# A change to a kernel

A Trainium2 kernel in raw Bass for eight cores. Each change is traced through the code before it is run; then its result is given, and at the end why.

## The inputs

From the reference program:

~~~python
kernel_name = 'mk_flamingo_gated_d1_seqx_r4_c58f4e'
~~~

The reference program's inputs, by name, type and shape, before any split over the cores:

~~~text
x: float32 [4, 1024, 256]
ctx_1024: float32 [4, 77, 256]
mask_BxS2_ff1: float32 [4, 77]
g_xattn: float32 [1]
g_ffn: float32 [1]
L0_xattn_wq: float32 [256, 256]
L0_xattn_wk: float32 [256, 256]
L0_xattn_wv: float32 [256, 256]
L0_xattn_ln_gamma: float32 [256]
L0_xattn_ln_beta: float32 [256]
L0_xattn_dense_w: float32 [256, 256]
L0_xattn_dense_b: float32 [256]
L0_ffn_wqkv: float32 [2, 256, 1536]
L0_ffn_q_scale: float32 [2, 64]
L0_ffn_k_scale: float32 [2, 64]
L0_ffn_wo: float32 [2, 512, 256]
L0_ffn_ln_g: float32 [2, 256]
L0_ffn_ln_b: float32 [2, 256]
L0_ffn_w1: float32 [2, 256, 1364]
L0_ffn_b1: float32 [2, 1364]
L0_ffn_w2: float32 [2, 682, 256]
L0_ffn_b2: float32 [2, 256]
~~~

## The kernel

This version passes the check below. Parts that the changes do not touch are left out, as marked.

~~~python
from contextlib import ExitStack
import numpy as np
import concourse.bass as bass
from concourse import mybir
from concourse.alu_op_type import AluOpType as ALU
ACT = mybir.ActivationFunctionType
AX = mybir.AxisListType
F32 = mybir.dt.float32
BF16 = mybir.dt.bfloat16
F32R = mybir.dt.float32r
P = 128
D = 256
DC = D // P
NB, S = 4, 1024
CTX = 77
LAYERS = 2
EPS5, EPS6 = 1e-5, 1e-6
XH, XD = 16, 16
XHC = P // XD
KVC = P + XHC
ROWS_OF_HEAD = S * XD // D
QT = S // P
H, HD = 8, 64
INNER = H * HD
HP = H // 2
HID = 682
MC = 114
NM = -(-HID // MC)
MW = [MC] * (NM - 1) + [HID - MC * (NM - 1)]
AW = DC * 3 * INNER + HP * D
MASKED = -1e30
NCORES = 8
T = 6
OWN = T - 1
FIRST_OUT = OWN * P
SECOND_AT = S - T * P
XHN = T * P // ROWS_OF_HEAD
GROUPS = ((1, 2), (3, 4, 5))
GMAX = max(len(g) for g in GROUPS)
NG = len(GROUPS)
XG = QT // 2
W1_PIECES = 4
YG = 2
NYG = T // YG
# ... lines 45 to 67 left out
def block_diagonal():
    f = np.arange(P)[:, None] // XD
    c = np.concatenate([np.arange(P) // XD, np.arange(XHC)])[None, :]
    return np.repeat((f == c).astype(np.float32)[:, None, :], DC, 1)
ROW = {"gamma": 0, "beta": D, "dense_b": 2 * D, "gates": 3 * D}
ROW["b2"] = ROW["gates"] + 2
ROW["qk_scale"] = ROW["b2"] + LAYERS * D
ROW_W = ROW["qk_scale"] + LAYERS * 2 * HD
COL = {"q_gamma": 0, "q_beta": DC, "mask": 2 * DC, "halo": 2 * DC + 1, "ln": 2 * DC + 2}
COL["b1"] = COL["ln"] + LAYERS * 2 * DC
COL_W = COL["b1"] + LAYERS * 2 * NM
def program(nc, ctx_in, x_seq, x_own, xw_in, dw, rows_in, cols_in, kv_rows_in, wqkv, wo, w1, w2,
            tables_in, masks_in, blocks_in, ident_in, out):
    ctx = ExitStack()
    with ctx:
# ... lines 83 to 89 left out
        def sem(name):
            return ctx.enter_context(nc.semaphore(name))
        def sems(names):
            return [sem(n) for n in names.split()]
# ... lines 94 to 106 left out
        def attn_views(w):
            return (w[:, 0:DC * 3 * INNER].rearrange("p (c n) -> p c n", c=DC),
                    w[:, DC * 3 * INNER:AW].rearrange("p (c n) -> p c n", c=HP))
        def w1_view(w):
            return w[:, :].rearrange("p (c n) -> p c n", c=DC)
# ... lines 112 to 116 left out
        XW = T * P + 2
# ... lines 118 to 137 left out
        NMAX = GMAX * P
# ... lines 139 to 153 left out
        ps = [ctx.enter_context(nc.psum_tensor(f"ps{i}", [P, 512], F32)) for i in range(8)]
# ... lines 155 to 179 left out
        NORM_TILES = {"lnx": (XG, 2), "lnq": (XG, 2), "lno": (YG, NYG), "lnf": (YG, NYG)}
# ... lines 181 to 202 left out
        halo_normed, ones_set, x1_gated = sems("halo_normed ones_set x1_gated")
        hT_ps, hT_ready, hTlo_ready, v_proj, k_proj, q_proj, v_ready = sems(
            "hT_ps hT_ready hTlo_ready v_proj k_proj q_proj v_ready")
        k_squared, k_summed, k_clipped, k_inverted = sems("k_squared k_summed k_clipped k_inverted")
        q_squared, q_summed, q_clipped, q_inverted = sems("q_squared q_summed q_clipped q_inverted")
        q_prod, khat_ready, k_prod, qT_ps, kT_ps, q_hi, q_lo, k_hi, k_lo = sems(
            "q_prod khat_ready k_prod qT_ps kT_ps q_hi q_lo k_hi k_lo")
        mask_ready, scored, maxed, exped, pT_ps, pTA_ready, pTB_ready, pv_done = sems(
            "mask_ready scored maxed exped pT_ps pTA_ready pTB_ready pv_done")
# ... lines 212 to 218 left out
        HALF_SPLIT = ((0, 0), (0, 1), (1, 0))
        def f32(ap):
            return ap.bitcast(F32)
        def attn_parts():
            return [tuple(w[:, :, i * INNER:(i + 1) * INNER] for w in (wqkv_in, *wqkv_s)) for i in range(3)]\
                + [(wo_in, *wo_s)]
        def kv_before(l, t):
            return t if l == 0 else T + t - 1
        def q_before(l, t):
            return l * OWN + t - 1
        def first_tile(l):
            return 0 if l == 0 else 1
        def row(name, width, at=0, parts=P):
            return rows[0:parts, ROW[name] + at:ROW[name] + at + width]
        def col(name, at=0, width=1, parts=P):
            return cols[0:parts, COL[name] + at:COL[name] + at + width]
        def inputs_ready(l, t):
            return t + 1 if l == 0 else T + OWN * (l - 1) + t
        def k_bank(t):
            return ps[5] if t else ps[0]
        def kT_bank(t):
            return ps[5] if t else ps[2]
        def v_bank(t):
            return ps[6] if t else ps[1]
        def linv_bank(t):
            return ps[4] if t + 1 < T else ps[5]
        def xT_bank(k, i):
            return ps[(0, 6)[k] + i]
        def queries_bank(k, i):
            return ps[(2, 6)[k] + i]
        def xqT_bank(k, i):
            return ps[(0, 2)[k] + i]
        def y_bank(t):
            return ps[(0, 1, 2, 3, 7, 4)[t]][:, 0:D]
        def group_width(g):
            return len(GROUPS[g]) * P
        def hnT_bank(g, c):
            return ps[6][:, c * group_width(g):(c + 1) * group_width(g)] if g == 0 else ps[5 - c][:, 0:group_width(g)]
        def hidden_bank(g, m, part):
            if g == 0:
                return ps[(5, 4, 0, 1, 2, 3)[m]][:, part * group_width(g):(part + 1) * group_width(g)]
            return ps[2 * (m % 2) + part][:, 0:group_width(g)]
        def output_bank(t):
            return ps[{1: 7, 2: 6, 3: 7, 4: 0, 5: 1}[t]][:, 0:D]
        def value_slot(l, t):
            return t if l == 0 else max(t - 1, 0)
        def head_of(a, i):
            return 4 * a + 2 * (i % 2) + i // 2
        def score_of(a, i):
            return ps[2 * a + i // 2][:, i % 2 * D:(i % 2 + 1) * D]
        @block.sync
        def _(sp):
            x_view = x_seq.rearrange("(w p) d -> p w d", p=P)
            sp.dma_start(xq[:, 0:XG, :], x_view[:, 0:XG, :]).then_inc(d_xq[0], 16)
            sp.dma_start(ident[:, :], ident_in).then_inc(d_ctx, 16)
            sp.dma_start(ctx_sb[:, :], ctx_in).then_inc(d_ctx, 16)
            sp.dma_start(xw[:, :, :], xw_in).then_inc(d_xw, 16)
            sp.dma_start(xq[:, XG:QT, :], x_view[:, XG:QT, :]).then_inc(d_xq[1], 16)
            sp.dma_start(cols[:, :], cols_in).then_inc(d_cols, 16)
            sp.dma_start(kv_rows[:, :, :], kv_rows_in.partition_broadcast(CTX)).then_inc(d_rows, 16)
            sp.dma_start(rows[:, :], rows_in.partition_broadcast(P)).then_inc(d_rows, 16)
            sp.dma_start(blocks[:, :, :], blocks_in).then_inc(d_blocks, 16)
            sp.dma_start(dw_sb[:, :, :], dw.rearrange("(c p) n -> p c n", p=P)).then_inc(d_dense, 16)
            sp.dma_start(state[:, :, :], x_own.rearrange("(w p) d -> p w d", p=P)).then_inc(d_own, 16)
            def load_qkv_weights(l):
                sp.dma_start(wqkv_in, wqkv[l].rearrange("(c p) n -> p c n", p=P)).then_inc(d_attn_w, 16)
            def load_output_weights(l):
                sp.dma_start(wo_in, wo[l].rearrange("(c p) n -> p c n", p=P)).then_inc(d_output_w, 16)
            def load_ffn_weights(l):
                sp.dma_start(w1_in, w1[l].rearrange("(c p) n -> p c n", p=P)).then_inc(d_ffn_w, 16)
                sp.dma_start(w2_in[0:MC, 0:NM - 1, :], w2[l][0:MC * (NM - 1), :].rearrange("(m p) n -> p m n", p=MC))\
                  .then_inc(d_ffn_w, 16)
                sp.dma_start(w2_in[0:MW[-1], NM - 1, :], w2[l][MC * (NM - 1):HID, :]).then_inc(d_ffn_w, 16)
            def load_shifted(l, t):
                half = slice(P, D)
                sp.wait_ge(x_attn, q_before(l, t) + 1)
                if l:
                    sp.wait_ge(hn_ready, q_before(l - 1, t) + 1)
                sp.dma_start(shifted[1:P - 1, t, :], state[0:P - 2, t, half]).then_inc(d_shifted[t], 16)
                sp.dma_start(shifted[P - 1:P, t, :], state[P - 2:P - 1, t, half]).then_inc(d_shifted[t], 16)
                sp.dma_start(shifted[0:1, t, :], state[P - 1:P, t - 1, half]).then_inc(d_shifted[t], 16)
            load_qkv_weights(0)
            load_output_weights(0)
            sp.dma_start(tab[:, 0, :, :, :, :], tables_in).then_inc(d_tab, 16)
            load_ffn_weights(0)
            for l in range(LAYERS):
                for t in range(1, T):
                    load_shifted(l, t)
                    if t == T - 3 and l + 1 < LAYERS:
                        sp.wait_ge(q_proj, q_before(l, T - 1) + 1)
                        load_qkv_weights(l + 1)
                if l + 1 < LAYERS:
                    load_output_weights(l + 1)
                    sp.wait_ge(x_ready, T + OWN * (l + 1))
                    load_ffn_weights(l + 1)
            out_view = out.rearrange("(w p) d -> p w d", p=P)
            for t in range(1, T):
                sp.wait_ge(summed_out, t)
                sp.dma_start(out_view[:, t - 1, :], x1[:, t, :]).then_inc(d_out, 16)
            sp.wait_ge(d_out, 16 * OWN)
        @block.gpsimd
        def _(pool):
# ... lines 321 to 325 left out
            def inverse_std(t, k, done):
                pool.wait_ge(ve_done[t], k + 1)
                pool.tensor_tensor(rs_of[t, k][:, :], ve_of[t, k][:, :], minus_half[:, 0:NORM_TILES[t][0]], ALU.pow)\
                    .then_inc(done, 1)
# ... lines 330 to 344 left out
            def split_attn(l, which):
                for i in which:
                    loaded, hi, lo = attn_parts()[i]
                    pool.wait_ge(attn_hi, 4 * l + i + 1)
                    pool.tensor_tensor(lo, loaded, f32(hi), ALU.subtract).then_inc(attn_lo_pool, 1)
# ... lines 350 to 355 left out
            def invert_norms(t, n, half, clipped, inverted):
                c = slice(half * H, half * H + H)
                pool.wait_ge(clipped, n + 1)
                pool.tensor_tensor(rn[:, t % 2, c], ssum[:, c], minus_half[:, 0:H], ALU.pow).then_inc(inverted, 1)
            def invert_k(l, t):
                invert_norms(t, kv_before(l, t), 0, k_clipped, k_inverted)
            def invert_q(l, t):
                invert_norms(t, q_before(l, t), 1, q_clipped, q_inverted)
            def rotate_keys(l, t):
                n = kv_before(l, t)
                pool.wait_ge(khat_ready, n + 1)
                pool.wait_ge(kT_ps, n)
                src = khat[:, :].rearrange("p (h d) -> p h d", h=H)
                pool.tensor_tensor(rot[:, 1, 0, :].rearrange("p (h d) -> p h d", h=H), src,
                                   tab[:, l, t:t + 1, 1, 0, :].to_broadcast((P, H, HD)), ALU.mult)
                dst = rot[:, 1, 1, :].rearrange("p (h a e) -> p h a e", h=H, a=2)
                src = khat[:, :].rearrange("p (h a e) -> p h a e", h=H, a=2)
                for a in range(2):
                    ins = pool.tensor_tensor(
                        dst[:, :, 1 - a, :], src[:, :, a, :],
                        tab[:, l, t:t + 1, 1, 1, a * 32:a * 32 + 32].to_broadcast((P, H, 32)), ALU.mult)
                ins.then_inc(k_prod, 1)
            def split_w1(l, piece, pieces):
                width = DC * 2 * HID // pieces
                part = slice(piece * width, (piece + 1) * width)
                pool.wait_ge(d_ffn_w, (l + 1) * 16 * 3)
                pool.tensor_tensor(w1_hi[:, part], w1_flat[:, part], ones[:, 0:1].to_broadcast((P, width)), ALU.mult)\
                    .then_inc(w1_rounded, 1)
                pool.wait_ge(w1_rounded, l * pieces + piece + 1)
                pool.tensor_tensor(w1_lo[:, part], w1_flat[:, part], f32(w1_hi[:, part]), ALU.subtract)\
                    .then_inc(w1_split, 1)
            def split_w2(l):
                parts = ((slice(0, MC), slice(0, NM - 1)), (slice(0, MW[-1]), slice(NM - 1, NM)))
                for r, m in parts:
                    width = (m.stop - m.start) * D
                    pool.tensor_tensor(w2_s[0][r, m, :].rearrange("p m n -> p (m n)"),
                                       w2_in[r, m, :].rearrange("p m n -> p (m n)"),
                                       ones[r, 0:1].to_broadcast((r.stop, width)), ALU.mult).then_inc(w2_rounded, 1)
                for i, (r, m) in enumerate(parts):
                    pool.wait_ge(w2_rounded, 2 * l + i + 1)
                    pool.tensor_tensor(w2_s[1][r, m, :], w2_in[r, m, :], f32(w2_s[0][r, m, :]),
                                       ALU.subtract).then_inc(w2_split, 1)
            def group_rstd(l, g):
                n = len(GROUPS[g])
                pool.wait_ge(ffn_var, l * NG + g + 1)
                pool.tensor_tensor(frs[:, 0:n], fve[:, 0:n], minus_half[:, 0:n], ALU.pow).then_inc(ffn_rstd, 1)
            def split_hnT(l, g):
                pool.wait_ge(hnT_hi, (l * NG + g) * DC + 1)
                pool.tensor_tensor(hnTl[:, 0, 0:group_width(g)], hnT[:, 0, 0:group_width(g)],
                                   f32(hnTh[:, 0, 0:group_width(g)]), ALU.subtract).then_inc(hnT_lo0, 1)
            def add_b2(l, g):
                for t in GROUPS[g]:
                    pool.wait_ge(hn_ready, q_before(l, t) + 1)
                    if t + 1 < T:
                        pool.wait_ge(d_shifted[t + 1], (l + 1) * 48)
                    pool.tensor_tensor(state[:, t, :], state[:, t, :], row("b2", D, l * D), ALU.add).then_inc(b2_added, 1)
            def split_hid(l, g):
                width = len(GROUPS[g]) * P
                for m in range(NM):
                    pool.wait_ge(hid_hi, (l * NG + g) * NM + m + 1)
                    pool.tensor_tensor(hidl[0:MW[m], m, 0:width], hid[0:MW[m], m, 0:width],
                                       f32(hidh[0:MW[m], m, 0:width]), ALU.subtract).then_inc(hid_lo, 1)
            invert_k(0, 0)
            rstd_and_shift("lnf", 2)
            invert_k(0, 1)
            split_attn(0, (3,))
            pool.wait_ge(ones_set, 1)
            pool.wait_ge(tab_ready, LAYERS)
            for l in range(LAYERS):
                for t in range(1, T):
                    if t == T - 1:
                        group_rstd(l, 0)
                    if t > 1 or l:
                        invert_k(l, t)
                    rotate_keys(l, t)
                    invert_q(l, t)
                    if l and t == 1:
                        split_attn(l, (3,))
                    if t in (2, 3):
                        split_w1(l, 2 * t - 4, W1_PIECES)
                        split_w1(l, 2 * t - 3, W1_PIECES)
                    if t == 4:
                        split_w2(l)
                split_hnT(l, 0)
                add_b2(l, 0)
                split_hid(l, 0)
                group_rstd(l, 1)
                split_hnT(l, 1)
                if l + 1 < LAYERS:
                    split_attn(l + 1, (2,))
                    split_hid(l, 1)
                    add_b2(l, 1)
                else:
                    add_b2(l, 1)
                    split_hid(l, 1)
        @block.scalar
        def _(act):
            act.wait_ge(ctxT_ps, 1)
            act.activation(ctxT[:, :, 0:CTX], ps[5][:, 0:D].rearrange("p (c t) -> p c t", c=DC)[:, :, 0:CTX],
                           ACT.Copy).then_inc(ctxT_ready, 1)
            def normalise(t, k, src, dst):
                for j in range(NORM_TILES[t][0]):
                    act.wait_ge(rs_done[t], k + 1)
                    act.activation(dst(j), src(j), ACT.Identity, bias=nm_of[t, k][:, j:j + 1],
                                   scale=rs_of[t, k][:, j:j + 1]).then_inc(normed[t], 1)
# ... lines 461 to 466 left out
            def q_in(k):
                normalise("lnq", k, lambda j: queries_bank(k, j // 2)[:, (j % 2) * D:(j % 2 + 1) * D], lambda j: qn[:, j, :])
# ... lines 469 to 511 left out
            def copy_hT(l, t):
                act.wait_ge(hT_ps, kv_before(l, t) + 1)
                act.activation(xT[:, 0, :, 1 + t * P:1 + (t + 1) * P], ps[6][:, 0:D].rearrange("p (c t) -> p c t", c=DC),
                               ACT.Copy).then_inc(hT_ready, 1)
            def square_k(l, t):
                n = kv_before(l, t)
                act.wait_ge(k_summed, n)
                act.wait_ge(k_proj, n + 1)
                act.activation(sq[:, 0, :], k_bank(t)[:, :], ACT.Square).then_inc(k_squared, 1)
            def square_q(l, t):
# ... lines 522 to 524 left out
                act.activation(sq[:, 1, :], ps[4][:, :], ACT.Square).then_inc(q_squared, 1)
            def copy_v(l, t):
                act.wait_ge(v_proj, kv_before(l, t) + 1)
                act.activation(values[:, value_slot(l, t), :], v_bank(t)[:, :], ACT.Copy).then_inc(v_ready, 1)
            def round_q(l, t):
                act.wait_ge(qT_ps, q_before(l, t) + 1)
                act.activation(qS[:, 0, :, :], ps[4][:, :].rearrange("p (h t) -> p h t", h=HP), ACT.Copy).then_inc(q_hi, 1)
            def round_k(l, t):
                act.wait_ge(kT_ps, kv_before(l, t) + 1)
                act.activation(kH[:, :, t, :], kT_bank(t)[:, :].rearrange("p (h t) -> p h t", h=HP), ACT.Copy)\
                   .then_inc(k_hi, 1)
            def exps(l, t, a):
                n = q_before(l, t)
                for i in range(4):
                    h = head_of(a, i)
                    act.wait_ge(maxed, 8 * n + 4 * a + i + 1)
                    act.activation(probs[:, a, i, :], probs[:, a, i, :], ACT.Exp, scale=-1.0,
                                   bias=minus_max[:, t % 2, h:h + 1], accum_out=lsum[:, t % 2, h:h + 1]).then_inc(exped, 1)
            def copy_pT(l, t, a):
                n = q_before(l, t)
                act.wait_ge(pT_ps, 2 * n + a + 1)
                act.wait_ge(pv_done, 2 * n)
                for i in range(2):
                    ins = act.activation(pT[:, a, 2 * i:2 * i + 2, :, :],
                                         ps[2 * a + i][:, :].rearrange("p (h b q) -> p h b q", h=2, b=2), ACT.Copy)
                ins.then_inc((pTA_ready, pTB_ready)[a], 1)
            def copy_o(l, t):
                n = q_before(l, t)
                act.wait_ge(pv_done, 2 * n + 2)
                act.wait_ge(on_ready, n)
                act.activation(oraw[:, :, :], ps[7][:, :].rearrange("p (h t) -> p h t", h=HP), ACT.Copy).then_inc(o_copied, 1)
            def step(l, t):
                if t > 1:
                    copy_o(l, t - 1)
                exps(l, t, 0)
                square_k(l, t + 1)
                exps(l, t, 1)
                copy_pT(l, t, 0)
                copy_pT(l, t, 1)
                square_q(l, t + 1)
                if t + 2 < T:
                    copy_hT(l, t + 2)
                round_q(l, t + 1)
                round_k(l, t + 1)
                if t + 2 < T:
                    copy_v(l, t + 2)
            def copy_hnT(l, g):
                act.wait_ge(expanded, (l * NG + g) * 2 * NM)
                for c in range(DC):
                    act.wait_ge(hnT_ps, (l * NG + g) * DC + (DC if g == 0 else c + 1))
                    act.activation(hnT[:, c, 0:group_width(g)], hnT_bank(g, c), ACT.Identity,
                                   bias=col("ln", l * 2 * DC + DC + c), scale=col("ln", l * 2 * DC + c)).then_inc(hnT_ready, 1)
            def gelu(l, g, m):
                act.wait_ge(expanded, (l * NG + g) * 2 * NM + 2 * m + (2 if g == 0 else 1))
                act.wait_ge(hid_ready, (l * NG + g) * NM + (m - 1 if m else 0))
                act.activation(gel[0:MW[m], m % 2, 0:group_width(g)], hidden_bank(g, m, 0)[0:MW[m]], ACT.Gelu,
                               bias=col("b1", l * 2 * NM + NM + m, parts=MW[m])).then_inc(gelu_ready, 1)
            act.preload_act_table_set("natural_log_exp_and_others")
            inner_input(0)
            copy_hT(0, 0)
            copy_hT(0, 1)
            act.wait_ge(y_centred, T)
            square_k(0, 0)
            inner_input(1)
            for l in range(LAYERS):
                if l:
                    act.preload_act_table_set("natural_log_exp_and_others")
                square_k(l, 1)
                if l == 0:
                    inner_input(2)
                    copy_v(l, 0)
                copy_v(l, 1)
                if l == 0:
                    round_k(l, 0)
                square_q(l, 1)
                if l == 0:
                    copy_hT(l, 2)
                round_q(l, 1)
                round_k(l, 1)
                copy_v(l, 2)
                for t in range(1, T - 1):
                    step(l, t)
                copy_o(l, T - 2)
                copy_hnT(l, 0)
                exps(l, T - 1, 0)
                exps(l, T - 1, 1)
                copy_pT(l, T - 1, 0)
                copy_pT(l, T - 1, 1)
                act.preload_act_table_set("gelu_and_others")
                act.wait_ge(pv_done, 2 * q_before(l, T - 1) + 1)
                gelu(l, 0, 0)
                copy_o(l, T - 1)
                for m in range(1, NM):
                    gelu(l, 0, m)
                if l + 1 < LAYERS:
                    round_attn(l + 1)
                copy_hnT(l, 1)
                for m in range(NM):
                    gelu(l, 1, m)
                    if l + 1 < LAYERS:
                        if m == 2:
                            copy_hT(l + 1, 1)
                        if m == 3:
                            round_output(l + 1)
                        if m == 4:
                            copy_hT(l + 1, 2)
        @block.tensor
        def _(pe):
# ... lines 633 to 709 left out
            transposes_q(1)
            key_values()
            pe.wait_ge(key_values_ready, 1)
            attend(0)
            attend(1)
            transposes_att()
            dense()
            def transpose_h(l, t, after, count):
                pe.wait_ge(x_ready, inputs_ready(l, t))
                if count:
                    pe.wait_ge(after, count)
                for c in range(DC):
                    mm = pe.transpose(ps[6][:, c * P:(c + 1) * P], state[:, t, c * P:(c + 1) * P], ident[:, :])
                mm.then_inc(hT_ps, 1)
            def project(l, t, i, bank, done):
                pe.wait_ge(hTlo_ready, kv_before(l, t) + 1)
                for c in range(DC):
                    at = t * P + 1 - c
                    for n, (a, b) in enumerate(HALF_SPLIT):
                        mm = pe.matmul(bank[:, :], xT[:, a, c, at:at + P], wqkv_s[b][:, c, i * INNER:(i + 1) * INNER],
                                       start=(c == n == 0), stop=(c == DC - 1 and n == 2))
                mm.then_inc(done, 1)
            def project_q(l, t):
                project(l, t, 0, ps[4], q_proj)
            def project_k(l, t):
                project(l, t, 1, k_bank(t), k_proj)
            def project_v(l, t):
                project(l, t, 2, v_bank(t), v_proj)
            def transpose_rotated(l, i, bank, done):
                for hp in range(HP):
                    for a in range(2):
                        mm = pe.matmul(bank[:, hp * P:(hp + 1) * P], rot[:, i, a, hp * P:(hp + 1) * P],
                                       ident[:, :], start=(a == 0), stop=(a == 1), is_transpose=True)
                mm.then_inc(done, 1)
            def transpose_q(l, t):
                pe.wait_ge(q_prod, q_before(l, t) + 1)
                pe.wait_ge(q_squared, q_before(l, t) + 1)
                transpose_rotated(l, 0, ps[4], qT_ps)
            def transpose_k(l, t):
                pe.wait_ge(k_prod, kv_before(l, t) + 1)
                transpose_rotated(l, 1, kT_bank(t), kT_ps)
            def score(l, t, a):
                n = q_before(l, t)
                pe.wait_ge((pTA_ready, pTB_ready)[a], n)
                if a == 0:
                    pe.wait_ge(q_hi, n + 1)
                    pe.wait_ge(q_lo, n + 1)
                    pe.wait_ge(k_hi, kv_before(l, t) + 1)
                    pe.wait_ge(k_lo, kv_before(l, t) + 1)
                for j in range(2):
                    for part, (b, keys) in enumerate(((0, kH), (1, kH), (0, kL))):
                        for i in range(2):
                            own = slice(HD * i, HD * i + HD)
                            mm = pe.matmul(score_of(a, 2 * i + j), qS[own, b, 2 * a + j, :],
                                           keys[own, 2 * a + j, t - 1:t + 1, :], start=(part == 0), stop=(part == 2))
                            if j == 1 and part == 2:
                                mm.then_inc(scored, 1)
# ... lines 767 to 775 left out
            def weigh(l, t, a):
                n = q_before(l, t)
                pe.wait_ge((pTA_ready, pTB_ready)[a], n + 1)
                pe.wait_ge(o_copied, n)
                if a == 0:
                    pe.wait_ge(v_ready, kv_before(l, t) + 1)
                for j in range(2):
                    hp = 2 * a + j
                    for b in range(2):
                        for half in range(2):
                            h = 2 * hp + half
                            mm = pe.matmul(ps[7][half * HD:(half + 1) * HD, hp * P:(hp + 1) * P],
                                           values[:, value_slot(l, t - 1 + b), h * HD:(h + 1) * HD],
                                           pT[:, a, 2 * half + j, b, :], start=(b == 0), stop=(b == 1))
                mm.then_inc(pv_done, 1)
            def spread_linv(l, t):
                pe.wait_ge(linv_wide_ready, q_before(l, t) + 1)
                for hp in range(HP):
                    mm = pe.transpose(linv_bank(t)[:, hp * P:(hp + 1) * P],
                                      linv_wide[:, hp * P:(hp + 1) * P], ident[:, :])
                mm.then_inc(linv_spread, 1)
            def project_out(l, t):
                pe.wait_ge(attn_lo_pool, 4 + 2 * l)
                pe.wait_ge(oTlo_ready, q_before(l, t) + 1)
                for hp in range(HP):
                    for n, (a, b) in enumerate(HALF_SPLIT):
                        mm = pe.matmul(ps[6][:, 0:D], oT[:, a, hp, :], wo_s[b][:, hp, :],
                                       start=(hp == n == 0), stop=(hp == HP - 1 and n == 2))
                mm.then_inc(wo_done, 1)
            def step(l, t):
                if t > 1:
                    pe.wait_ge(q_hi, q_before(l, t) + 1)
                    pe.wait_ge(q_lo, q_before(l, t) + 1)
                    spread_linv(l, t - 1)
                score(l, t, 0)
                score(l, t, 1)
                project_k(l, t + 1)
                if t > 1:
                    pe.wait_ge(on_ready, q_before(l, t - 1) + 1)
                project_q(l, t + 1)
                transpose_p(l, t, 0)
                transpose_p(l, t, 1)
                if t > 1:
                    pe.wait_ge(v_ready, kv_before(l, t + 1) + 1)
                    project_out(l, t - 1)
                weigh(l, t, 0)
                if t + 2 < T:
                    if t > 1:
                        transpose_h(l, t + 2, x_attn, q_before(l, t))
                    else:
                        transpose_h(l, t + 2, v_ready, kv_before(l, t + 1) + 1)
                transpose_q(l, t + 1)
                transpose_k(l, t + 1)
                weigh(l, t, 1)
                if t + 2 < T:
                    project_v(l, t + 2)
            def transpose_hn(l, g):
                if g:
                    pe.wait_ge(hid_ready, (l * NG + g - 1) * NM + 2)
                for c in range(DC):
                    for j, t in enumerate(GROUPS[g]):
                        pe.wait_ge(hn_ready, q_before(l, t) + 1)
                        mm = pe.transpose(hnT_bank(g, c)[:, j * P:(j + 1) * P], hn[:, j, c * P:(c + 1) * P], ident[:, :])
                    mm.then_inc(hnT_ps, 1)
            def expand(l, g, m):
                base = l * NG + g
                if g:
                    pe.wait_ge(hid_ready, base * NM + (m - 1 if m else 0))
                for part, off in ((0, HID), (1, 0)):
                    bank = hidden_bank(g, m, part)
                    for c in range(DC):
                        pe.wait_ge((hnT_lo0, hnT_lo1)[c], base + 1)
                        w = slice(off + m * MC, off + m * MC + MW[m])
                        for n, (i, j) in enumerate(HALF_SPLIT):
                            mm = pe.matmul(bank[0:MW[m]], w1_s[i][:, c, w], (hnTh, hnTl)[j][:, c, 0:group_width(g)],
                                           start=(c == n == 0), stop=(c == DC - 1 and n == 2))
                    mm.then_inc(expanded, 1)
            def contract(l, g, j):
                t = GROUPS[g][j]
                for m in range(NM):
                    pe.wait_ge(hid_lo, (l * NG + g) * NM + m + 1)
                    for k, (a, b) in enumerate(HALF_SPLIT):
                        mm = pe.matmul(output_bank(t), (hidh, hidl)[a][0:MW[m], m, j * P:(j + 1) * P],
                                       w2_s[b][0:MW[m], m, :], start=(m == k == 0), stop=(m == NM - 1 and k == 2))
                mm.then_inc(contracted, 1)
            transpose_h(0, 0, None, 0)
            transpose_h(0, 1, hTlo_ready, 1)
            pe.wait_ge(attn_lo_pool, 3)
            project_k(0, 0)
            project_k(0, 1)
            pe.wait_ge(y_centred, T)
            project_q(0, 1)
            project_v(0, 0)
            project_v(0, 1)
            transpose_k(0, 0)
            transpose_h(0, 2, v_ready, kv_before(0, 1) + 1)
            transpose_q(0, 1)
            transpose_k(0, 1)
            project_v(0, 2)
            for l in range(LAYERS):
                for t in range(1, T - 1):
                    step(l, t)
                t = T - 1
                pe.wait_ge(x_attn, q_before(l, t - 1))
                transpose_hn(l, 0)
                pe.wait_ge(q_hi, q_before(l, t) + 1)
                pe.wait_ge(q_lo, q_before(l, t) + 1)
                spread_linv(l, t - 1)
                score(l, t, 0)
                score(l, t, 1)
                pe.wait_ge(w1_split, (l + 1) * W1_PIECES)
                expand(l, 0, 0)
                transpose_p(l, t, 0)
                pe.wait_ge(on_ready, q_before(l, t - 1) + 1)
                expand(l, 0, 1)
                transpose_p(l, t, 1)
                project_out(l, t - 1)
                weigh(l, t, 0)
                weigh(l, t, 1)
                expand(l, 0, 2)
                pe.wait_ge(hid_ready, l * NG * NM + 1)
                spread_linv(l, t)
                expand(l, 0, 3)
                pe.wait_ge(x_attn, q_before(l, t))
                project_out(l, t)
                expand(l, 0, 4)
                expand(l, 0, 5)
                pe.wait_ge(w2_split, (l + 1) * 2)
                contract(l, 0, 0)
                transpose_hn(l, 1)
                pe.wait_ge(x_attn, q_before(l, t) + 1)
                contract(l, 0, 1)
                more = l + 1 < LAYERS
                for m in range(NM):
                    expand(l, 1, m)
                    if more and m == 2:
                        transpose_h(l + 1, 1, x_ready, inputs_ready(l + 1, 2))
                    if more and m == 4:
                        transpose_h(l + 1, 2, hTlo_ready, kv_before(l + 1, 1) + 1)
                if more:
                    pe.wait_ge(attn_lo, 2 * (l + 1))
                    pe.wait_ge(attn_lo_pool, 4 + 2 * l + 1)
                    project_k(l + 1, 1)
                    project_q(l + 1, 1)
                pe.wait_ge(*((x_ready, inputs_ready(l + 1, 1)) if more else (summed_out, 1)))
                contract(l, 1, 0)
                if more:
                    pe.wait_ge(hTlo_ready, kv_before(l + 1, 2) + 1)
                    project_v(l + 1, 1)
                contract(l, 1, 1)
                if more:
                    transpose_q(l + 1, 1)
                    transpose_k(l + 1, 1)
                contract(l, 1, 2)
                if more:
                    pe.wait_ge(v_ready, kv_before(l + 1, 1) + 1)
                    project_v(l + 1, 2)
                    pe.wait_ge(x_ready, inputs_ready(l + 1, T - 1))
        @block.vector
        def _(dve):
            dve.memset(ones[:, :], 1.0).then_inc(ones_set, 1)
            dve.memset(vp[:, :, P:KVC], 1.0).then_inc(vp_ones, 1)
            def stats(t, k, src, eps):
                n = NORM_TILES[t][0]
                for j in range(n):
                    dve.bn_stats(st_of[t, k][:, j, :], src(j)).then_inc(st_done[t], 1)
                dve.wait_ge(st_done[t], n * (k + 1))
                for j in range(n):
                    dve.bn_aggr(mv_of[t, k][:, j, :], st_of[t, k][:, j, :]).then_inc(mv_done[t], 1)
                dve.wait_ge(mv_done[t], n * (k + 1))
                dve.tensor_scalar(nm_of[t, k][:, :], mv_of[t, k][:, :, 0], -1.0, None, ALU.mult)
                dve.tensor_scalar(ve_of[t, k][:, :], mv_of[t, k][:, :, 1], eps, None, ALU.add).then_inc(ve_done[t], 1)
            def x_stats(k):
                dve.wait_ge(d_xq[k], 16)
                stats("lnx", k, lambda j: xq[:, XG * k + j, :], EPS5)
            def q_stats(k):
                dve.wait_ge(queries_ps, 2 * k + 2)
                stats("lnq", k, lambda j: queries_bank(k, j // 2)[:, (j % 2) * D:(j % 2 + 1) * D], EPS6)
            def context_stats():
                dve.wait_ge(ctx_projected, 1)
                for i in range(2):
                    dve.bn_stats(cst[:, i, :], ps[4][0:CTX, i * D:(i + 1) * D]).then_inc(ctx_stats, 1)
# ... lines 958 to 994 left out
                def heads(j):
                    return ps[4 + j][:, 0:DC * KVC].rearrange("p (c n) -> p c n", c=DC)
# ... lines 997 to 1013 left out
            def y_stats(k):
                dve.wait_ge(dense_done, (k + 1) * YG)
                stats("lno", k, lambda j: y_bank(k * YG + j), EPS6)
# ... lines 1017 to 1056 left out
            def split_hT(l, t):
                n = kv_before(l, t)
                dve.wait_ge(hT_ready, n + 1)
                part = slice(1 + t * P, 1 + (t + 1) * P)
                dve.tensor_tensor(xT[:, 1, :, part], ps[6][:, 0:D].rearrange("p (c t) -> p c t", c=DC),
                                  f32(xT[:, 0, :, part]), ALU.subtract).then_inc(hTlo_ready, 1)
            def split_oT(l, t):
                n = q_before(l, t)
                dve.wait_ge(on_ready, n + 1)
                dve.tensor_copy(oT[:, 0, :, :], onorm[:, :, :]).then_inc(oT_ready, 1)
                dve.wait_ge(oT_ready, n + 1)
                dve.tensor_tensor(oT[:, 1, :, :], onorm[:, :, :], f32(oT[:, 0, :, :]), ALU.subtract).then_inc(oTlo_ready, 1)
            def sum_squares(l, n, half, squared, summed, clipped):
# ... lines 1070 to 1075 left out
                dve.tensor_scalar(ssum[:, c], ssum[:, c], 1e-24, (1.0, 1.0 / 64.0)[half], ALU.max, ALU.mult)\
                   .then_inc(clipped, 1)
            def sum_k(l, t):
                sum_squares(l, kv_before(l, t), 0, k_squared, k_summed, k_clipped)
            def sum_q(l, t):
                sum_squares(l, q_before(l, t), 1, q_squared, q_summed, q_clipped)
            def rotate(l, t, i, src, done):
# ... lines 1083 to 1090 left out
                ins.then_inc(done, 1)
            def rotate_queries(l, t):
                n = q_before(l, t)
                dve.wait_ge(q_proj, n + 1)
                dve.wait_ge(qT_ps, n)
                rotate(l, t, 0, ps[4][:, :], q_prod)
            def rotate_halo_keys():
                dve.wait_ge(khat_ready, 1)
                rotate(0, 0, 1, khat[:, :], k_prod)
            def normalise_keys(l, t):
                n = kv_before(l, t)
                dve.wait_ge(k_inverted, n + 1)
                dve.wait_ge(k_prod, n)
                dve.tensor_tensor(khat[:, :].rearrange("p (h d) -> p h d", h=H),
                                  k_bank(t)[:, :].rearrange("p (h d) -> p h d", h=H),
                                  rn[:, t % 2, 0:H].unsqueeze(2).to_broadcast((P, H, HD)), ALU.mult).then_inc(khat_ready, 1)
            def split_q(l, t):
                dve.wait_ge(q_hi, q_before(l, t) + 1)
                dve.tensor_tensor(qS[:, 1, :, :], ps[4][:, :].rearrange("p (h t) -> p h t", h=HP), f32(qS[:, 0, :, :]),
                                  ALU.subtract).then_inc(q_lo, 1)
            def split_k(l, t):
                dve.wait_ge(k_hi, kv_before(l, t) + 1)
                dve.tensor_tensor(kL[:, :, t, :], kT_bank(t)[:, :].rearrange("p (h t) -> p h t", h=HP), f32(kH[:, :, t, :]),
                                  ALU.subtract).then_inc(k_lo, 1)
            def row_max(l, t, a):
                n = q_before(l, t)
                dve.wait_ge(q_inverted, n + 1)
                dve.wait_ge(mask_ready, 1)
                mask = mask_sb[:, min(t - 1, 1), :, :].rearrange("p b k -> p (b k)")
                for i in range(4):
                    h = head_of(a, i)
                    dve.wait_ge(scored, 4 * n + 2 * a + i // 2 + 1)
                    dve.tensor_tensor_reduce(out=probs[:, a, i, :], in0=score_of(a, i), in1=mask,
                                             scale=rn[:, t % 2, H + h:H + h + 1], scalar=-MASKED, op0=ALU.add, op1=ALU.min,
                                             accum_out=minus_max[:, t % 2, h:h + 1]).then_inc(maxed, 1)
            def add_to_state(l, t):
                dve.wait_ge(wo_done, q_before(l, t) + 1)
                dve.tensor_tensor(state[:, t, :], ps[6][:, 0:D], state[:, t, :], ALU.add).then_inc(x_attn, 1)
            def invert_sums(l, t):
                n = q_before(l, t)
                dve.wait_ge(exped, 8 * n + 8)
                dve.reciprocal(linv[:, :], lsum[:, t % 2, :]).then_inc(linv_ready, 1)
                dve.wait_ge(linv_ready, n + 1)
                dve.wait_ge(linv_spread, n)
                dve.tensor_copy(linv_wide[:, :].rearrange("p (h d) -> p h d", h=H),
                                linv[:, :].unsqueeze(2).to_broadcast((P, H, HD))).then_inc(linv_wide_ready, 1)
            def normalise_o(l, t):
                n = q_before(l, t)
                dve.wait_ge(linv_spread, n + 1)
                dve.wait_ge(o_copied, n + 1)
                dve.tensor_tensor(onorm[:, :, :], oraw[:, :, :],
                                  linv_bank(t)[:, :].rearrange("p (h t) -> p h t", h=HP), ALU.mult).then_inc(on_ready, 1)
            def tile_stats(l, g, which):
                dve.wait_ge(ffn_rstd, l * NG + g)
                for j in which:
                    t = GROUPS[g][j]
                    dve.wait_ge(x_attn, q_before(l, t) + 1)
                    dve.bn_stats(fst[:, j, 0, :], state[:, t, 0:P]).then_inc(ffn_stats, 1)
                    dve.wait_ge(d_shifted[t], (l + 1) * 48)
                    dve.bn_stats(fst[:, j, 1, :], shifted[:, t, :]).then_inc(ffn_stats, 1)
            def group_var(l, g):
                n, before = len(GROUPS[g]), q_before(l, GROUPS[g][0])
                dve.wait_ge(ffn_stats, 2 * (before + n))
                for j in range(n):
                    dve.bn_aggr(fmv[:, j, :], fst[:, j, :, :]).then_inc(ffn_moments, 1)
                dve.wait_ge(ffn_moments, before + n)
                dve.tensor_scalar(fve[:, 0:n], fmv[:, 0:n, 1], EPS5, None, ALU.add).then_inc(ffn_var, 1)
            def group_apply(l, g):
                base = l * NG + g
                dve.wait_ge(ffn_rstd, base + 1)
                dve.wait_ge(hnT_ps, base * DC)
                for j, t in enumerate(GROUPS[g]):
                    dve.tensor_scalar(hn[:, j, 0:P], state[:, t, 0:P], fmv[:, j, 0:1], frs[:, j:j + 1],
                                      ALU.subtract, ALU.mult)
                    dve.tensor_scalar(hn[:, j, P:D], shifted[:, t, :], fmv[:, j, 0:1], frs[:, j:j + 1],
                                      ALU.subtract, ALU.mult).then_inc(hn_ready, 1)
            def step(l, t):
                row_max(l, t, 0)
                if t > 1:
                    normalise_o(l, t - 1)
                row_max(l, t, 1)
                if t == T - 2:
                    tile_stats(l, 0, (0, 1))
                    group_var(l, 0)
                sum_k(l, t + 1)
                if t > 1:
                    split_oT(l, t - 1)
                normalise_keys(l, t + 1)
                rotate_queries(l, t + 1)
                if t > 1:
                    add_to_state(l, t - 1)
                sum_q(l, t + 1)
                if t == T - 2:
                    group_apply(l, 0)
                if t + 2 < T:
                    split_hT(l, t + 2)
                invert_sums(l, t)
                split_q(l, t + 1)
                split_k(l, t + 1)
            def round_hnT(l, g):
                width = len(GROUPS[g]) * P
                for c in range(DC):
                    dve.wait_ge(hnT_ready, (l * NG + g) * DC + c + 1)
                    dve.tensor_copy(hnTh[:, c, 0:width], hnT[:, c, 0:width]).then_inc(hnT_hi, 1)
                dve.wait_ge(hnT_hi, (l * NG + g + 1) * DC)
                dve.tensor_tensor(hnTl[:, 1, 0:width], hnT[:, 1, 0:width], f32(hnTh[:, 1, 0:width]), ALU.subtract)\
                   .then_inc(hnT_lo1, 1)
            def gate(l, g, m):
                base, width = l * NG + g, group_width(g)
                dve.wait_ge(gelu_ready, base * NM + m + 1)
                dve.wait_ge(expanded, base * 2 * NM + 2 * m + 2)
                dve.wait_ge(contracted, q_before(l, GROUPS[g][0]))
                dve.scalar_tensor_tensor(out=hid[0:MW[m], m, 0:width], in0=hidden_bank(g, m, 1)[0:MW[m]],
                                         scalar=col("b1", l * 2 * NM + m, parts=MW[m]), in1=gel[0:MW[m], m % 2, 0:width],
                                         op0=ALU.add, op1=ALU.mult).then_inc(hid_ready, 1)
                dve.wait_ge(hid_ready, base * NM + m + 1)
                dve.tensor_copy(hidh[0:MW[m], m, 0:width], hid[0:MW[m], m, 0:width]).then_inc(hid_hi, 1)
            def add_output(l, t):
                n = q_before(l, t)
                if l + 1 < LAYERS:
                    dve.wait_ge(b2_added, n + 1)
                    dve.wait_ge(contracted, n + 1)
                    dve.tensor_tensor(state[:, t, :], output_bank(t), state[:, t, :], ALU.add).then_inc(x_ready, 1)
                else:
                    dve.wait_ge(x1_gated, t)
# ... lines 1216 to 1222 left out
            def split_attn(l, i):
                loaded, hi, lo = attn_parts()[i]
                dve.wait_ge(attn_hi, 4 * l + i + 1)
                dve.tensor_tensor(lo, loaded, f32(hi), ALU.subtract).then_inc(attn_lo, 1)
# ... lines 1227 to 1231 left out
            y_stats(2)
            dve.wait_ge(column_zeroed, 1)
            split_hT(0, 0)
            residual(1)
            split_hT(0, 1)
            centre(2)
            sum_k(0, 0)
            residual(2)
            normalise_keys(0, 0)
            sum_k(0, 1)
            rotate_halo_keys()
            normalise_keys(0, 1)
            rotate_queries(0, 1)
            split_k(0, 0)
            sum_q(0, 1)
            split_hT(0, 2)
            split_q(0, 1)
            split_k(0, 1)
            for l in range(LAYERS):
                last = l + 1 == LAYERS
                for t in range(1, T - 1):
                    step(l, t)
                t = T - 1
                round_hnT(l, 0)
                row_max(l, t, 0)
                normalise_o(l, t - 1)
                row_max(l, t, 1)
                split_oT(l, t - 1)
                add_to_state(l, t - 1)
                invert_sums(l, t)
                gate(l, 0, 0)
                normalise_o(l, t)
                split_oT(l, t)
                gate(l, 0, 1)
                gate(l, 0, 2)
                add_to_state(l, t)
                tile_stats(l, 1, (0, 1))
                gate(l, 0, 3)
                gate(l, 0, 4)
                gate(l, 0, 5)
                tile_stats(l, 1, (2,))
                group_var(l, 1)
                group_apply(l, 1)
                if last:
                    for t in GROUPS[0]:
                        gate_state(l, t)
                round_hnT(l, 1)
                for t in GROUPS[0]:
                    add_output(l, t)
                if not last:
                    split_attn(l + 1, 0)
                    split_attn(l + 1, 1)
                for m in range(NM):
# ... lines 1285 to 1296 left out
                else:
                    sum_k(l + 1, 1)
                    normalise_keys(l + 1, 1)
                    rotate_queries(l + 1, 1)
                    sum_q(l + 1, 1)
                    add_output(l, 3)
# ... lines 1303 to 1306 left out
def kernel(x, ctx_1024, mask_BxS2_ff1, g_xattn, g_ffn, L0_xattn_wq, L0_xattn_wk, L0_xattn_wv, L0_xattn_ln_gamma,
# ... lines 1308 to 1331 left out
        def by_head(a):
            parts = a.reshape(a.shape[:-1] + (XH, XD))
            return np.concatenate([parts[..., h, :] for h in heads], -1)
# ... lines 1335 to 1350 left out
    args = [nc.dram_tensor(n, in_maps[0][n].shape, mybir.dt.from_np(in_maps[0][n].dtype), kind="ExternalInput").ap()
            for n in names]
    out = nc.dram_tensor("out", (OWN * P, D), F32, kind="ExternalOutput").ap()
# ... lines 1354 to 1358 left out
~~~

## The check

Each version is built for the chip and then run in the instruction-level simulator with its race detector on. The run must end, and the outputs must be finite and agree with the reference within bounds. A version can fail by a data race, a semaphore race, a deadlock, NaN or inf, wrong values, a read of memory that it has not written, or a refusal by the build. The simulator fills memory that was never written with NaN and refuses most reads of bytes that still belong to an earlier tile.

## Change 1, to the kernel above

~~~diff
--- before.py
+++ after.py
@@ -423,16 +423,17 @@
             pool.wait_ge(tab_ready, LAYERS)
             for l in range(LAYERS):
                 for t in range(1, T):
-                    if t == T - 1:
-                        group_rstd(l, 0)
                     if t > 1 or l:
                         invert_k(l, t)
                     rotate_keys(l, t)
+                    if t == T - 1:
+                        group_rstd(l, 0)
+                    if t in (2, 3):
+                        split_w1(l, 2 * t - 4, W1_PIECES)
                     invert_q(l, t)
                     if l and t == 1:
                         split_attn(l, (3,))
                     if t in (2, 3):
-                        split_w1(l, 2 * t - 4, W1_PIECES)
                         split_w1(l, 2 * t - 3, W1_PIECES)
                     if t == 4:
                         split_w2(l)
@@ -554,10 +555,8 @@
                 act.wait_ge(on_ready, n)
                 act.activation(oraw[:, :, :], ps[7][:, :].rearrange("p (h t) -> p h t", h=HP), ACT.Copy).then_inc(o_copied, 1)
             def step(l, t):
-                if t > 1:
-                    copy_o(l, t - 1)
                 exps(l, t, 0)
-                square_k(l, t + 1)
+                copy_v(l, t + 1)
                 exps(l, t, 1)
                 copy_pT(l, t, 0)
                 copy_pT(l, t, 1)
@@ -566,8 +565,9 @@
                     copy_hT(l, t + 2)
                 round_q(l, t + 1)
                 round_k(l, t + 1)
+                copy_o(l, t)
                 if t + 2 < T:
-                    copy_v(l, t + 2)
+                    square_k(l, t + 2)
             def copy_hnT(l, g):
                 act.wait_ge(expanded, (l * NG + g) * 2 * NM)
                 for c in range(DC):
@@ -601,10 +601,9 @@
                     copy_hT(l, 2)
                 round_q(l, 1)
                 round_k(l, 1)
-                copy_v(l, 2)
+                square_k(l, 2)
                 for t in range(1, T - 1):
                     step(l, t)
-                copy_o(l, T - 2)
                 copy_hnT(l, 0)
                 exps(l, T - 1, 0)
                 exps(l, T - 1, 1)
@@ -732,6 +731,9 @@
             def project_q(l, t):
                 project(l, t, 0, ps[4], q_proj)
             def project_k(l, t):
+                if t > 1 or l:
+                    pe.wait_ge(k_hi, kv_before(l, t))
+                    pe.wait_ge(k_lo, kv_before(l, t))
                 project(l, t, 1, k_bank(t), k_proj)
             def project_v(l, t):
                 project(l, t, 2, v_bank(t), v_proj)
@@ -803,13 +805,9 @@
                                        start=(hp == n == 0), stop=(hp == HP - 1 and n == 2))
                 mm.then_inc(wo_done, 1)
             def step(l, t):
-                if t > 1:
-                    pe.wait_ge(q_hi, q_before(l, t) + 1)
-                    pe.wait_ge(q_lo, q_before(l, t) + 1)
-                    spread_linv(l, t - 1)
                 score(l, t, 0)
                 score(l, t, 1)
-                project_k(l, t + 1)
+                project_v(l, t + 1)
                 if t > 1:
                     pe.wait_ge(on_ready, q_before(l, t - 1) + 1)
                 project_q(l, t + 1)
@@ -819,16 +817,19 @@
                     pe.wait_ge(v_ready, kv_before(l, t + 1) + 1)
                     project_out(l, t - 1)
                 weigh(l, t, 0)
+                transpose_q(l, t + 1)
                 if t + 2 < T:
                     if t > 1:
                         transpose_h(l, t + 2, x_attn, q_before(l, t))
                     else:
                         transpose_h(l, t + 2, v_ready, kv_before(l, t + 1) + 1)
-                transpose_q(l, t + 1)
                 transpose_k(l, t + 1)
                 weigh(l, t, 1)
+                pe.wait_ge(q_hi, q_before(l, t + 1) + 1)
+                pe.wait_ge(q_lo, q_before(l, t + 1) + 1)
+                spread_linv(l, t)
                 if t + 2 < T:
-                    project_v(l, t + 2)
+                    project_k(l, t + 2)
             def transpose_hn(l, g):
                 if g:
                     pe.wait_ge(hid_ready, (l * NG + g - 1) * NM + 2)
@@ -871,16 +872,13 @@
             transpose_h(0, 2, v_ready, kv_before(0, 1) + 1)
             transpose_q(0, 1)
             transpose_k(0, 1)
-            project_v(0, 2)
+            project_k(0, 2)
             for l in range(LAYERS):
                 for t in range(1, T - 1):
                     step(l, t)
                 t = T - 1
                 pe.wait_ge(x_attn, q_before(l, t - 1))
                 transpose_hn(l, 0)
-                pe.wait_ge(q_hi, q_before(l, t) + 1)
-                pe.wait_ge(q_lo, q_before(l, t) + 1)
-                spread_linv(l, t - 1)
                 score(l, t, 0)
                 score(l, t, 1)
                 pe.wait_ge(w1_split, (l + 1) * W1_PIECES)
@@ -928,8 +926,7 @@
                     transpose_k(l + 1, 1)
                 contract(l, 1, 2)
                 if more:
-                    pe.wait_ge(v_ready, kv_before(l + 1, 1) + 1)
-                    project_v(l + 1, 2)
+                    project_k(l + 1, 2)
                     pe.wait_ge(x_ready, inputs_ready(l + 1, T - 1))
         @block.vector
         def _(dve):
@@ -1165,28 +1162,26 @@
                     dve.tensor_scalar(hn[:, j, P:D], shifted[:, t, :], fmv[:, j, 0:1], frs[:, j:j + 1],
                                       ALU.subtract, ALU.mult).then_inc(hn_ready, 1)
             def step(l, t):
+                sum_k(l, t + 1)
                 row_max(l, t, 0)
+                normalise_keys(l, t + 1)
+                row_max(l, t, 1)
+                rotate_queries(l, t + 1)
                 if t > 1:
-                    normalise_o(l, t - 1)
-                row_max(l, t, 1)
+                    add_to_state(l, t - 1)
                 if t == T - 2:
                     tile_stats(l, 0, (0, 1))
                     group_var(l, 0)
-                sum_k(l, t + 1)
-                if t > 1:
-                    split_oT(l, t - 1)
-                normalise_keys(l, t + 1)
-                rotate_queries(l, t + 1)
-                if t > 1:
-                    add_to_state(l, t - 1)
+                invert_sums(l, t)
                 sum_q(l, t + 1)
                 if t == T - 2:
                     group_apply(l, 0)
                 if t + 2 < T:
                     split_hT(l, t + 2)
-                invert_sums(l, t)
                 split_q(l, t + 1)
                 split_k(l, t + 1)
+                normalise_o(l, t)
+                split_oT(l, t)
             def round_hnT(l, g):
                 width = len(GROUPS[g]) * P
                 for c in range(DC):
@@ -1254,9 +1249,7 @@
                 t = T - 1
                 round_hnT(l, 0)
                 row_max(l, t, 0)
-                normalise_o(l, t - 1)
                 row_max(l, t, 1)
-                split_oT(l, t - 1)
                 add_to_state(l, t - 1)
                 invert_sums(l, t)
                 gate(l, 0, 0)
~~~

### Trace

1. Hunks in order.
 - Pool loop: `group_rstd(l, 0)` moves behind `rotate_keys`; the first `split_w1` piece moves ahead of `invert_q`.
 - ACT `step`: `copy_o(l, t)` and `square_k(l, t + 2)` at the end, `copy_v(l, t + 1)` between the two `exps`. Touches ps5, ps6, ps7, `sq`, `oraw`, `values`.
 - ACT prelude: `square_k(l, 2)` replaces `copy_v(l, 2)`; the tail `copy_o(l, T - 2)` goes.
 - PE `project_k`: new waits on `k_hi`, `k_lo`.
 - PE `step`: `project_v(t+1)` early, `spread_linv(t)` and `project_k(t+2)` at the end, `transpose_q` before `transpose_h`. Touches ps4, ps5, ps6.
 - PE prelude and tails: `project_k(.., 2)` replaces `project_v(.., 2)`; a `v_ready` wait is removed; the tail `spread_linv(t-1)` goes.
 - DVE `step` reordered; the tail loses `normalise_o` and `split_oT` of T-2.

2. Coverage of calls. Layer 0, k: tiles 0, 1, 2 in the prelude, then step t gives t+2 for t=1..3, that is 3, 4, 5. v: 0 and 1 in the prelude, then 2..5 in steps 1..4. `square_k` and `copy_v` run over the same tiles. Layer 1: k 1, 2 then 3..5; v 1 then 2..5. o: `copy_o`, `normalise_o`, `split_oT` and `spread_linv` take 1..4 in steps and 5 in the tail. Every semaphore count therefore keeps one increment per tile, in tile order.

3. ps5, is it overwritten early? `project_k(0,2)` waits `k_hi` and `k_lo` at `kv_before(0,2)` = 2, met by tiles 0 and 1. The readers of k(1), `square_k` and `normalise_keys`, precede `transpose_k` through k_squared, k_clipped, k_inverted, khat_ready and k_prod. In a middle trip, step 2 ends with `project_k(0,4)`, waiting for 4 (tiles 0..3). `project_k(1,1)` waits for 6, met by tile 5 of layer 0. `project_k(1,2)` waits for 7, tile (1,1). Tile (0,1) has no new wait, but k(0) lies in ps0 and ps2. No overlap on ps5.

4. Can that wait of 7 hang? On ACT, `round_k(1,1)` follows `copy_v(1,1)`, `square_q(1,1)` and `round_q(1,1)`; the PE instructions feeding them stand before `contract(l, 1, 2)`. `split_k(1,1)` on DVE lies in left-out lines. What the printed part shows is that all contractions precede `project_k(l + 1, 2)`, so a preceding `add_output` is fed; nothing visible closes a cycle.

5. ps4. Step t: `project_q(t+1)` is read by `square_q` and `rotate`, and `transpose_q` waits `q_prod` and `q_squared`. After `round_q` and `split_q`, PE waits `q_hi`, `q_lo` at `q_before(l, t + 1) + 1` and spreads linv(t). `normalise_o(t)` reads it. Step t+1 waits `on_ready` at `q_before(l, t)+1` before the next `project_q`. For t=1 there is no such wait, but layer 0 linv(5) lies in ps5, and `score(l,1,0)` has waited q_hi and q_lo. In the tail, `expand(l, 0, 1)` writes ps4 only after `on_ready` for tile 4. Ordered.

6. ps6 within steps. `project_v(t+1)` waits `hTlo_ready`, so both readers of the transposed tile are done. `project_out(t-1)` waits v_ready(t+1). `transpose_h(t+2)` waits `x_attn` at `q_before(l, t)`, or v_ready at t=1. At the end, `transpose_hn(l, 0)` waits `x_attn` for tile 3, the last ps6 reader.

7. ps6 at the layer boundary: the removed `v_ready` wait guarded v(1,1). Does `project_v(1,2)`, now in `step(1,1)`, overwrite ps6 before `copy_v(1,1)` has read it? `score(1,1,0)` waits `q_hi` and `k_hi` for tile (1,1), and `project_k(1,2)` waits k_hi 7. On ACT those come from `round_q(l, 1)` and `round_k(l, 1)`, both after `copy_v(l, 1)`. The Trainium skill's PSUM page states that ScalarE's queue is strict FIFO. The kernel already leans on that: in `copy_pT` only the second activation increments, covering the first. The read is ordered.

8. ps6 in the tail. The old `split_oT(4)` came after `round_hnT`, so `oTlo_ready` also protected hnT in ps6. That is now lost, as `split_oT(4)` runs in step 4. `project_out(l,4)` still follows `expand(l, 0, 0)`, which waits `hnT_lo0` and `hnT_lo1`; the latter waits both `hnT_ready` counts, hence both ACT reads of ps6. Still protected.

9. Deadlock, step t. DVE: `sum_k(t+1)` needs `square_k`, issued at the end of the previous ACT step. `row_max` needs scores and q_inverted(t). `normalise_keys` needs `invert_k(t+1)`. `rotate_queries` needs `project_q(t+1)`, which needs on_ready(t-1), given at the end of the previous step. `add_to_state(t-1)` needs `project_out`, which needs `transpose_p` and v_ready(t+1); both `row_max` calls are already past, so both `exps` run.
 `invert_sums(t)` needs those exps and linv_spread(t-1). `sum_q` needs `square_q`, after `copy_pT`, whose pv_done is from the previous tile. `split_hT` needs `transpose_h`, whose x_attn is already given. `split_q` and `split_k` follow the PE transposes. `normalise_o(t)` needs `weigh(t,1)`, `copy_o(t)` and `spread_linv(t)`, all of which need only earlier items. ACT `copy_o(t)` waits on_ready n, the preceding tile. The step closes without a cycle.

10. Pool at t=5: `rotate_keys(5)` needs khat(5), produced in DVE step 4 before `group_var`; then `group_rstd` serves `group_apply`, and `invert_q(5)` needs `sum_q(5)`, before `group_apply`. No cycle. `split_w1` in layer 1 at t=2 waits `(l + 1) * 16 * 3` = 96; that load waits `x_ready` 11, and PE waits the same count before `step(1,1)`. It cannot depend on invert_q(1,2). Its overwrite of layer 0's w1 follows khat(1,2), hence `project_k(1,2)`, hence every layer 0 `expand`.

11. SBUF reuse. `oT`: `split_oT(t)` follows `add_to_state(t-1)`, which waited wo_done; in the tail `add_to_state(4)` precedes `split_oT(5)`. `linv_wide` waits `linv_spread` n. `oraw` waits on_ready n. `sq[:, 0]` waits k_summed. `ssum` is rewritten after the prior k_inverted or q_inverted wait on DVE. `rn` alternates on t % 2 and its old reader precedes the new clip. `khat` and `rot` keep their k_prod, kT_ps and qT_ps waits.

12. Weights and values. SP reloads `wqkv_in` after q_proj of tile 5; `project_v(0,5)` now comes shortly before `project_q(0,5)` on PE. In layer 0 `copy_v(5)` writes slot 5 in step 4 and the tail's `weigh(5)` waits its v_ready. `square_q`, `transpose_p` and `sum_squares` are partly left out; their calls keep their tile order.

13. No new operand form or semaphore writer appears. The riskiest access is `project_v(1,2)` into ps6 without the removed wait, closed by `pe.wait_ge(k_hi, kv_before(l, t))` together with ACT's order. The remaining doubt is the hidden DVE lines around the layer boundary. The forecast is a pass.

Verdict before the run: it passes the check (chance of passing: 85 in 100).

### Result

The version passed the check. It also gave the right result on a Trainium2 chip.

## Why change 1 passed

A near version deadlocked:

~~~text
DeadlockException: Deadlock detected!
simulate(): machine quiescent with 15 timeline(s) still parked — deadlock:
  Core 0: PL waits for DVE, DVE waits for PL.
  Core 0: PL is stuck at I-381 (TensorTensor, kernel.py:401): ffn_var (Sem232) is 0 and must be >= 1. DVE I-4065 (TensorScalarPtr, kernel.py:1154) would add 1, but comes 23 instructions after I-4033, where DVE is stuck; 3 more instructions would add to it.
  Core 0: DVE is stuck at I-4033 (EventSemaphore, just before kernel.py:1101): k_inverted (Sem199) is 5 and must be >= 6. PL I-383 (TensorTensor, kernel.py:359) would add 1, but comes 1 instruction after I-381, where PL is stuck; 5 more instructions would add to it.
[cut]
~~~

From that version to this one:

~~~diff
--- before.py
+++ after.py
@@ -424,9 +424,9 @@
             for l in range(LAYERS):
                 for t in range(1, T):
-                    if t == T - 1:
-                        group_rstd(l, 0)
                     if t > 1 or l:
                         invert_k(l, t)
                     rotate_keys(l, t)
+                    if t == T - 1:
+                        group_rstd(l, 0)
                     if t in (2, 3):
                         split_w1(l, 2 * t - 4, W1_PIECES)
~~~

The easiest break is the cross-wait between Pool and DVE at t = 5. DVE's `step(l, 4)` now runs `sum_k`, `normalise_keys(l, 5)` and `rotate_queries` before `group_var(l, 0)`. `normalise_keys` waits for `k_inverted`, which Pool raises in `invert_k(l, 5)`; `group_rstd` waits for `ffn_var`, which DVE raises in `group_var`.

In the near version Pool still issued `group_rstd(l, 0)` first. Its run stops with Pool at I-381, `ffn_var` 0 where 1 is needed, and DVE at I-4033, `k_inverted` 5 where 6 is needed. Pool's I-383 would supply the sixth count but stands behind I-381; DVE's I-4065 would supply `ffn_var` but stands behind I-4033. Each count is queued behind the other engine's wait.

Placing `group_rstd(l, 0)` after `invert_k(l, t)` and `rotate_keys(l, t)` breaks the cycle: DVE gets 6, writes `khat`, reaches `group_var`, and Pool then goes on. `invert_q(l, 5)` behind it is safe because the printed DVE wait for its count is in the tail's `row_max(l, t, 0)`, after `group_var`. Before change 1 the early `group_rstd` was harmless, since DVE ran `group_var` ahead of `sum_k` and `normalise_keys`.

The deciding rule, program order on each queue plus counted waits, comes from the code and the message.

The trace in hindsight. Step 10 decided it: khat(5) is "produced in DVE step 4 before group_var", so Pool must serve the keys before `group_rstd`. It did not spell out the `k_inverted` wait of 6 or test the old Pool order. Step 4 rested partly on left-out DVE lines for `split_k(1,1)`, and step 12 on partly left-out helpers; the clean run settles the doubt whether the wait of 7 hangs. Step 13 ranked the ps6 overwrite as the riskiest access; that removed wait was sound, while the near run shows the Pool order to be the tighter place.

To carry over. When one engine's work is reordered so that it consumes a peer's result before producing what that peer waits for, check the peer's program order for the same pair. Here the `normalise_keys`/`group_var` order on DVE requires `invert_k` before `group_rstd` on Pool.
